# A change to a kernel

A Trainium2 kernel in raw Bass. Each change is traced through the code before it is run; then its result is given, and at the end why.

## The inputs

From the reference program:

~~~python
kernel_name = 'mk_gnn_resnorm_d2_gnn_r8_b2e21c'
~~~

The reference program's inputs, by name, type and shape:

~~~text
x: float32 [12500, 128]
src: int32 [212500]
dst: int32 [212500]
edge_type_8: int32 [212500]
edge_weight: float32 [212500]
L0_gnn_W_msg: float32 [128, 128]
L0_gnn_b_msg: float32 [128]
L0_gnn_W_out: float32 [128, 128]
L0_gnn_b_out: float32 [128]
L1_gnn_w1: float32 [8, 128, 128]
L1_gnn_sl1: float32 [128, 128]
L1_gnn_b1: float32 [128]
L1_gnn_w2: float32 [8, 128, 128]
L1_gnn_sl2: float32 [128, 128]
L1_gnn_b2: float32 [128]
~~~

## The kernel

This version passes the check below. Parts that the changes do not touch are left out, as marked.

~~~python
from contextlib import ExitStack
import concourse.bass as bass
from concourse import mybir
P = 128
F32 = mybir.dt.float32
I32 = mybir.dt.int32
ALU = mybir.AluOpType
ACT = mybir.ActivationFunctionType
AX = mybir.AxisListType.X
UNROLL = 4
RING = 2 * UNROLL
TPG = 8
HALF = TPG // 2
GROUP = TPG * P
ROWS = 104
# ... lines 16 to 25 stand in the diff
        self.u = u
        self.static = isinstance(s, int)
    def block(self, behind, count, first=0):
        if self.static and not 0 <= self.s + self.u - behind < count:
            return None
        return Block(self.s + (self.u - behind), first, self.u - behind)
    def group(self, q, per_step, count, first=0):
        g = self.s * per_step + (self.u * per_step + q)
        if self.static and not 0 <= g < count:
            return None
        return Block(g, first, self.u * per_step + q, RING)
def pipeline(eng, emit, steps, full):
    lo = -(-(full[0] + UNROLL) // UNROLL)
    hi = max(full[1] // UNROLL, lo)
    for s in range(lo * UNROLL):
        emit(At(s - s % UNROLL, s % UNROLL))
    if hi > lo:
        with eng.Fori(lo, hi) as i:
            for u in range(UNROLL):
                emit(At(i * UNROLL, u))
    for s in range(hi * UNROLL, steps):
        emit(At(s - s % UNROLL, s % UNROLL))
def need(eng, sem, value):
    if isinstance(value, int) and value <= 0:
        return
    eng.wait_ge(sem, value)
def build(nc, x, src, dst, edge_type, edge_weight, W_msg, b_msg, W_out, b_out,
          w1, sl1, b1, w2, sl2, b2, out):
    N, D = x.shape
    E = src.shape[0]
    R = w1.shape[0]
    assert D == P
    BLOCKS = -(-N // P)
    NP = BLOCKS * P
    TAIL = N - (BLOCKS - 1) * P
    GROUPS = -(-(-(-E // GROUP)) // RING) * RING
    EXTRA = -(-BLOCKS // RING) * RING
    SLOTS = -(-(GROUPS + EXTRA) // ROWS) * ROWS
    CHUNKS = SLOTS // ROWS
    assert GROUPS == 2 * ROWS and UNROLL % 2 == 0
    LAG = -(-(GROUPS // 2 * P - N) // P) + 1
    PAIR = RING // UNROLL
# ... lines 68 to 70 left out
    with ctx:
        def sb(name, shape, dt=F32):
            return ctx.enter_context(nc.sbuf_tensor(name, shape, dt))
        def sem(name):
            return ctx.enter_context(nc.semaphore(name))
        def ring_sems(name, n):
            return [sem(f"{name}{i}") for i in range(n)]
        msg_table = nc.dram_tensor("msg_table", (N, D), F32, kind="Internal").ap()
        rel_tables = [nc.dram_tensor(f"rel_table{i}", (NP * R, D), F32, kind="Internal").ap()
                      for i in range(2)]
        x1_dram = nc.dram_tensor("x1_dram", (NP, D), F32, kind="Internal").ap()
        agg = sb("agg", [P, NP + P])
        msg_index = sb("msg_index", [P, SLOTS, TPG], I32)
        rel_index = sb("rel_index", [P, SLOTS, TPG], I32)
        place = sb("place", [P, SLOTS, TPG])
        weight = sb("weight", [P, SLOTS, TPG])
        base_row = sb("base_row", [1, SLOTS], I32)
        unfit_sb = sb("unfit_sb", [1, 1], I32)
        ident = sb("ident", [P, P])
        columns = sb("columns", [P, P])
        ones = sb("ones", [P, P])
        eps = sb("eps", [P, 1])
        wm = sb("wm", [P, D])
        wo = sb("wo", [P, D])
        bo = sb("bo", [1, D])
        bm = sb("bm", [P, D])
# ... lines 97 to 100 left out
        rows = sb("rows", [P, RING, TPG, D])
# ... lines 102 to 113 left out
        raws = [[sb(f"raw0_{a}", [P, GROUP], F32 if a == "weight" else I32)
# ... lines 115 to 117 left out
        flt = [sb(f"flt_{a}", [P, GROUP]) for a in ("src", "rel", "place")]
        low = sb("low", [ROWS, CHUNKS])
        beyond = sb("beyond", [ROWS, 2])
        least = sb("least", [ROWS, 2])
        early = sb("early", [ROWS, 2])
        before = sb("before", [P, P])
        quads = rows[0:ROWS, 0:RING // 2, :, :].rearrange("p u t (n f) -> p (u t n) f", f=4)
        sorted_dram = nc.dram_tensor("sorted_edges", (SLOTS * GROUP, 4), F32,
                                     kind="Internal").ap()
# ... lines 127 to 133 left out
        bank = [ctx.enter_context(nc.psum_tensor(f"bank{i}", [P, 512], F32)) for i in range(8)]
        ps_tab = [bank[0], bank[1]]
        ps_edge = [bank[2], bank[3]]
        ps_a = bank[4]
        ps_t = [bank[6], bank[7]]
        ps_sheet = [bank[4], bank[5]]
        ps_columns = bank[5][:, 0:P]
        ps_bm = bank[5][:, P:P + D]
        s_const = sem("s_const")
        s_w = sem("s_w")
        s_raw = [ring_sems(f"s_raw{c}", 4) for c in range(2)]
        class LayoutSems:
            def __init__(self, name):
                self.clear = sem(f"{name}_clear")
                self.dve = sem(f"{name}_dve")
                self.flt = sem(f"{name}_flt")
                self.tr = sem(f"{name}_tr")
                self.te = sem(f"{name}_te")
                self.low = sem(f"{name}_low")
                self.cnt = sem(f"{name}_cnt")
                self.flag = sem(f"{name}_flag")
        lay, lay2 = LayoutSems("lay"), LayoutSems("lay2")
# ... lines 156 to 166 left out
        class NodeSems:
            def __init__(self, name, ln=False, table=False):
                if ln or not table or name == "msg":
                    self.xin = ring_sems(f"{name}_xin", UNROLL)
                    self.xuse = sem(f"{name}_xuse")
                if ln:
                    self.sums = sem(f"{name}_sums")
                    self.a = sem(f"{name}_a")
                    self.bn = sem(f"{name}_bn")
                    self.mv = sem(f"{name}_mv")
                    self.std = sem(f"{name}_std")
                    self.rstd = sem(f"{name}_rstd")
                    self.norm = sem(f"{name}_norm")
                    self.nst = ring_sems(f"{name}_nst", UNROLL)
                if table:
                    self.t = sem(f"{name}_t")
                    self.feat = sem(f"{name}_feat")
                    self.prod = sem(f"{name}_prod")
                    self.tabd = sem(f"{name}_tabd")
                    self.taba = sem(f"{name}_taba")
                    self.agg = sem(f"{name}_agg")
                    self.tst = ring_sems(f"{name}_tst", UNROLL)
        msg_sems = NodeSems("msg", table=True)
        node_sems = [NodeSems("n0", ln=True, table=True), NodeSems("n1", table=True),
                     NodeSems("n2", ln=True)]
        s_cut = sem("s_cut")
        s_pool_turn = sem("s_pool_turn")
        s_dve_turn = sem("s_dve_turn")
        s_zero = sem("s_zero")
        s_spread = sem("s_spread")
        class EdgeSems:
            def __init__(self, name):
                self.index = sem(f"{name}_index")
                self.rows = [ring_sems(f"{name}_rows{k}", 2) for k in range(RING)]
                self.hot = sem(f"{name}_hot")
                self.scaled = sem(f"{name}_scaled")
# ... lines 203 to 209 stand in the diff
        BATCHES = 8
        def load_edges(eng, c):
            if c:
                eng.wait_ge(lay.clear, 1)
            for k, a in enumerate((src, dst, edge_type, edge_weight)):
                left = min(E - c * ROWS * GROUP, ROWS * GROUP)
                full, part = divmod(left, GROUP)
                at, done = c * ROWS * GROUP, 0
                for m in ([full] if full == ROWS else [full // 16 * 16, full % 16]):
                    eng.dma_start(raws[c][k][done:done + m, :],
                                  a[at:at + m * GROUP].rearrange("(p n) -> p n", p=m)
                                  ).then_inc(s_raw[c][k], 16)
                    at, done = at + m * GROUP, done + m
                if part:
                    eng.dma_start(raws[c][k][done:done + 1, 0:part],
                                  a[at:at + part].rearrange("(p n) -> p n", p=1)
                                  ).then_inc(s_raw[c][k], 16)
        def load_sorted(eng):
            for c in range(CHUNKS):
                need(eng, lay2.tr, BATCHES * c)
                eng.dma_start(quads, sorted_dram[c * ROWS * GROUP:(c + 1) * ROWS * GROUP, :]
                              .rearrange("(p n) f -> p n f", p=ROWS)).then_inc(s_quads, 16)
        def dve_layout(sems, chunks, sorted_edges):
            link = [0]
            def linked(ins):
                ins.then_inc(sems.dve, 1)
                link[0] += 1
                nc.vector.wait_ge(sems.dve, link[0])
            if not sorted_edges:
                for k, empty in enumerate((0, int(NO_NODE), 0, 0)):
                    ins = nc.vector.memset(raws[1][k][96:ROWS, :], empty)
# ... lines 241 to 267 stand in the diff
            ins = nc.vector.tensor_copy(base_row[0:1, 0:chunks * ROWS],
                                        bank[0][0:1, 0:chunks * ROWS])
            if not sorted_edges:
                nc.vector.wait_ge(sems.cnt, 1)
                ins = nc.vector.tensor_scalar(unfit_sb[0:1, 0:1], bank[1][0:1, 0:1],
                                              float(E - GROUPS * GROUP), None, ALU.add)
            ins.then_inc(sems.flag, 1)
        def pe_layout(sems, chunks, sorted_edges):
# ... lines 276 to 285 stand in the diff
                            t = h * HALF + j
                            ins = nc.tensor.transpose(bank[batch % 8][:, j * ROWS:(j + 1) * ROWS],
                                                      a[:, t * P:(t + 1) * P],
                                                      ident[0:ROWS, 0:ROWS])
                        ins.then_inc(sems.tr, 1)
                        batch += 1
            need(nc.tensor, sems.te, batch)
            for c in range(chunks):
                ins = nc.tensor.matmul(bank[0][0:1, c * ROWS:(c + 1) * ROWS], low[:, c:c + 1],
                                       ident[0:ROWS, 0:ROWS], start=True, stop=True)
            ins.then_inc(sems.low, 1)
            if not sorted_edges:
                faults = [a[:, c:c + 1] for a in (beyond, early) for c in range(chunks)]
                for i, a in enumerate(faults):
                    ins = nc.tensor.matmul(bank[1][0:1, 0:1], a, ones[0:ROWS, 0:1], start=i == 0,
                                           stop=i == len(faults) - 1)
                ins.then_inc(sems.cnt, 1)
            nc.tensor.wait_ge(sems.flag, 1)
# ... lines 304 to 310 stand in the diff
                            a[:, c * ROWS:(c + 1) * ROWS, h * HALF:(h + 1) * HALF],
                            bank[batch % 8][:, 0:HALF * ROWS].rearrange("p (j g) -> p g j",
                                                                        j=HALF),
                            ACT.Copy).then_inc(sems.te, 1)
                        batch += 1
            nc.scalar.wait_ge(sems.te, batch)
        EP = max(d for d in range(1, P + 1) if E % d == 0)
        TILES = E // EP
        PARTS = -(-TILES // GROUP)
        while TILES % PARTS:
            PARTS += 1
        PT = TILES // PARTS
        def sync_sort(eng):
# ... lines 324 to 328 left out
            for n in range(2 * PARTS):
                need(eng, s_partuse, n)
                for k, a in enumerate((src, dst, edge_type, edge_weight)):
                    a = a.rearrange("(p t) -> p t", p=EP)
                    at = (n % PARTS) * PT
                    eng.dma_start(raw[k][0:EP, 0:PT], a[:, at:at + PT]).then_inc(s_part, 16)
            eng.wait_ge(s_dealt, 16 * TILES)
            load_sorted(eng)
            eng.wait_ge(lay2.tr, BATCHES * CHUNKS)
            eng.wait_ge(s_quads, 16 * CHUNKS)
        def dve_sort():
            v = nc.vector
            links = [0]
            def linked(ins):
                ins.then_inc(s_link, 1)
# ... lines 344 to 349 stand in the diff
            for n in range(2 * PARTS):
                deal = n >= PARTS
                v.wait_ge(s_part, 4 * 16 * (n + 1))
                for k in range(3):
                    ins = v.tensor_copy(flt[k][0:EP, 0:PT], raw[k][0:EP, 0:PT])
                linked(ins)
                linked(v.tensor_scalar(raw[0][0:EP, 0:PT], raw[1][0:EP, 0:PT], P.bit_length() - 1,
                                       None, ALU.logical_shift_right))
                if n == PARTS:
# ... lines 359 to 365 left out
                    v.sem_inc(s_start, 1)
                    v.wait_ge(s_start, 2)
                    linked(v.tensor_copy(sums[0:BLOCKS, 0, :], bank[2][0:BLOCKS, 0:P]))
                    v.sem_inc(s_start, 1)
                    v.wait_ge(s_start, 4)
                    linked(v.tensor_copy(fill[:, :], bank[3][:, 0:BLOCKS]))
                first, each = links[0], 7 if deal else 2
                with v.Fori(0, PT) as t:
                    step = [0]
                    def then(ins):
                        ins.then_inc(s_link, 1)
                        step[0] += 1
                        v.wait_ge(s_link, t * each + (first + step[0]))
# ... lines 379 to 381 left out
                    v.sem_inc(s_member, 1)
                    v.wait_ge(s_ranked, t + (n * PT + 1))
                    if deal:
# ... lines 385 to 394 left out
                        v.sem_inc(s_quad, 1)
# ... lines 396 to 401 left out
                v.sem_inc(s_partuse, 1)
        def pe_sort():
            p = nc.tensor
            for n in range(2 * PARTS):
                if n == PARTS:
# ... lines 407 to 410 left out
                    p.matmul(bank[3][:, 0:BLOCKS], sums[0:BLOCKS, 0, :],
                             before[0:BLOCKS, 0:BLOCKS], start=True, stop=True
                             ).then_inc(s_start, 1)
                with p.Fori(0, PT) as t:
                    p.wait_ge(s_member, t + (n * PT + 1))
                    p.matmul(bank[0][0:EP, 0:BLOCKS], before[0:EP, 0:EP], member[0:EP, :],
                             start=True, stop=True)
                    p.matmul(bank[1][:, 0:BLOCKS], ones[0:EP, :], member[0:EP, :],
# ... lines 419 to 424 stand in the diff
                pass_waits(g, s_pool_turn)
                g.indirect_dma_start(sorted_dram,
                                     bass.IndirectOffsetOnAxis(ap=slot[0:EP, :], axis=0),
                                     quad[0:EP, :], None).then_inc(s_dealt, 16)
        def pass_waits(eng, sem):
            eng.sem_inc(sem, 1)
        def rows_in(st):
            return TAIL if isinstance(st.b, int) and st.b == BLOCKS - 1 else P
        def span(st, n=P):
            if isinstance(st.b, int):
                return slice(st.b * P, st.b * P + n)
            return bass.ds(st.b * P, n)
# ... lines 437 to 448 stand in the diff
                k = step.u * PAIR + q
                last = Block(step.b * PAIR + (q - RING), first, k, RING)
                if isinstance(last.n, int) and last.n < 0:
                    continue
                for h in range(2):
                    nc.scalar.wait_ge(sems.rows[k][h], gathered(last))
            nc.scalar.activation(
                index[:, step.u, :],
                table_index[:, at_index(step.b * PAIR + lead, PAIR), :].rearrange(
                    "p g t -> p (g t)"), ACT.Copy).then_inc(sems.index, 1)
        def act_relu(layer, sems, st):
            if layer:
                return
            for h in range(2):
                nc.scalar.wait_ge(sems.scaled, st.n * 2 + (h + 1))
                v = rows[:, st.u, h * HALF:(h + 1) * HALF, :]
                nc.scalar.activation(v, v, ACT.Relu).then_inc(sems.relu, 1)
        def pool_gather(layer, sems, st, step):
            table = msg_table if layer == 0 else rel_tables[layer - 1]
            q = st.u % PAIR
            if q == 0:
                nc.gpsimd.wait_ge(sems.index, step.n + 1)
            need(nc.gpsimd, sems.prod, st.n - RING + 1)
            pass_waits(nc.gpsimd, s_pool_turn)
            for t in range(TPG):
                nc.gpsimd.indirect_dma_start(
                    rows[:, st.u, t, :], None, table,
# ... lines 476 to 481 stand in the diff
            nc.vector.tensor_tensor(
                out=onehot[:, k, :, :],
                in0=ps_columns.unsqueeze(1).to_broadcast([P, TPG, P]),
                in1=group_cols(place, st, lead).rearrange("p o t -> p (o t)").unsqueeze(2)
                .to_broadcast([P, TPG, P]),
# ... lines 487 to 499 stand in the diff
            base = nc.vector.value_load(base_row[0:1, at_index(st.b + lead)], min_val=0,
                                        max_val=N)
            nc.vector.wait_ge(sems.prod, st.n + 1)
            need(nc.vector, sems.added, st.n)
            window = agg[:, bass.ds(base, P)]
            nc.vector.tensor_tensor(out=window, in0=window, in1=ps_edge[k][:, 0:P],
                                    op=ALU.add).then_inc(sems.added, 1)
        def pe_group(layer, sems, st):
            k = st.u % 2
            nc.tensor.wait_ge(sems.hot, st.n + 1)
            need(nc.tensor, sems.added, st.n - 1)
            for h in range(2):
                if layer == 0:
                    nc.tensor.wait_ge(sems.relu, st.n * 2 + (h + 1))
                else:
                    nc.tensor.wait_ge(sems.rows[st.u][h], gathered(st))
                for j in range(HALF):
                    t = h * HALF + j
                    ins = nc.tensor.matmul(ps_edge[k][:, 0:P], rows[:, st.u, t, :],
                                           onehot[:, k, t, :], start=t == 0, stop=t == TPG - 1)
            ins.then_inc(sems.prod, 1)
        def edge_step(eng, layer, sems, at, groups, lead, first):
            steps = groups // PAIR
            if eng is nc.scalar:
                if at.static and at.s + at.u == 0:
                    for s in range(IDX_LEAD):
                        act_index(layer, sems, Block(s, first // PAIR, s), lead, first)
                ahead = at.block(-IDX_LEAD, steps, first // PAIR)
                if ahead is not None:
                    act_index(layer, sems, ahead, lead, first)
            for q in range(PAIR):
                st = at.group(q, PAIR, groups, first)
                if eng is nc.vector:
                    if st is not None:
                        dve_group(layer, sems, st, lead)
                    last = at.group(q - 1, PAIR, groups, first)
                    if last is not None:
                        dve_add(sems, last, lead)
                elif st is not None:
                    if eng is nc.scalar:
                        act_relu(layer, sems, st)
                    elif eng is nc.gpsimd:
                        pool_gather(layer, sems, st, at.block(0, steps, first // PAIR))
                    elif eng is nc.tensor:
                        pe_group(layer, sems, st)
        def edge_loop(eng, layer, sems, groups, lead, first):
            steps = groups // PAIR
            pipeline(eng, lambda at: edge_step(eng, layer, sems, at, groups, lead, first),
                     steps + (eng is nc.vector), (1, steps - IDX_LEAD))
        QUAD = 4
        SHEET = QUAD * P
        SHEETS = -(-N // SHEET)
        CUT = (N - (SHEETS - 1) * SHEET) // QUAD
# ... lines 553 to 559 stand in the diff
            r = parts(st)
            runs = [(0, r)] if r % 16 == 0 else [(0, r // 16 * 16), (r // 16 * 16, r)]
            for n, (p0, p1) in enumerate(runs):
                if p0 == p1:
                    continue
                far = dram[at_index(st.b * SHEET + p0 * QUAD, (p1 - p0) * QUAD), :].rearrange(
# ... lines 566 to 569 left out
        def load_sheet(eng, st):
            need(eng, msg_sems.xuse, st.n - UNROLL + 1)
            move_sheet(eng, st, sheet_in, x, True, msg_sems.xin)
        def message_table(eng):
            s = msg_sems
            def emit(at):
                st = at.block(0, SHEETS)
                if eng is nc.sync and st is not None:
                    eng.wait_ge(s.tabd, st.n + 1)
                    move_sheet(eng, st, sheet_out, msg_table, False, s.tst)
                    ahead = at.block(-UNROLL, SHEETS)
                    if ahead is not None:
                        load_sheet(eng, ahead)
                if eng is nc.tensor and st is not None:
                    r = parts(st)
                    eng.wait_ge(s.xin[st.u], loaded(st))
                    if r % 16:
                        eng.wait_ge(s_cut, 16)
                    need(eng, s.feat, st.n - 1)
                    for u in range(QUAD):
                        ins = eng.transpose(ps_t[st.u % 2][:, u * P:u * P + r],
                                            sheet_in[0:r, st.u, u * D:(u + 1) * D],
                                            ident[0:r, 0:r])
                    ins.then_inc(s.xuse, 1)
                if eng is nc.scalar and st is not None:
                    eng.wait_ge(s.xuse, st.n + 1)
                    need(eng, s.prod, st.n - 1)
                    w = slice(0, parts(st))
# ... lines 598 to 603 stand in the diff
                    need(eng, s.tst[st.u], loaded(st) - 16)
                    eng.tensor_copy(sheet_out[0:r, st.u, :], ps_sheet[st.u % 2][0:r, :]
                                    ).then_inc(s.tabd, 1)
                st = at.block(1, SHEETS)
                if eng is nc.tensor and st is not None:
                    r = parts(st)
                    eng.wait_ge(s.feat, st.n + 1)
                    need(eng, s.tabd, st.n - 1)
                    for u in range(QUAD):
                        ins = eng.matmul(ps_sheet[st.u % 2][0:r, u * D:(u + 1) * D],
# ... lines 614 to 622 stand in the diff
        def act_nodes(layer, stage):
            sems = node_sems[layer]
            st = stage(PRODUCTS[layer] + 1) if layer < 2 else None
            if st is not None:
                k = st.u % 2
                nc.scalar.wait_ge(sems.prod, st.n + 1)
                need(nc.scalar, sems.tst[st.u], loaded(st) - 16)
                nc.scalar.activation(tab[:, st.u, H:RD], ps_tab[1][:, :], ACT.Copy
                                     ).then_inc(sems.taba, 1)
                nc.scalar.activation(agg[:, span(st)], ps_t[k][:, P:2 * P], ACT.Identity,
                                     bias=br[layer][:, :]).then_inc(sems.agg, 1)
            st = stage(0)
            if st is not None:
                k = st.u % 2
                if layer == 1:
                    need(nc.scalar, sems.prod, st.n - 1)
                    nc.scalar.activation(feat[:, k, :], agg[:, span(st)], ACT.Relu
                                         ).then_inc(sems.feat, 1)
                else:
                    need(nc.scalar, sems.a, st.n - 1)
# ... lines 643 to 646 left out
            if st is not None:
                k = st.u % 2
                nc.scalar.wait_ge(sems.t, st.n + 1)
                need(nc.scalar, sems.prod, st.n - 1)
# ... lines 651 to 653 left out
            if st is not None and layer != 1:
                k = st.u % 2
                nc.scalar.wait_ge(sems.mv, st.n + 1)
                need(nc.scalar, sems.rstd, st.n - 1)
                nc.scalar.activation(std[:, k, :], mv[:, k, 1:2], ACT.Sqrt, bias=eps[:, :]
                                     ).then_inc(sems.std, 1)
        def pe_nodes(layer, stage):
            sems = node_sems[layer]
            st = stage(0) if layer != 1 else None
            if st is not None:
                k = st.u % 2
                nc.tensor.wait_ge(sems.sums, st.n + 1)
                need(nc.tensor, sems.xuse, st.n)
                if layer == 0:
                    nc.tensor.matmul(ps_a[:, 0:D], sums[:, k, :], wo[:, :], start=True,
                                     stop=False)
                    ins = nc.tensor.matmul(ps_a[:, 0:D], ones[0:1, :], bo[0:1, :],
                                           start=False, stop=True)
                else:
                    ins = nc.tensor.transpose(ps_a[:, 0:D], sums[:, k, :], ident[:, :])
                ins.then_inc(sems.a, 1)
            st = stage(2) if layer == 0 else None
            if st is not None:
                k = st.u % 2
                nc.tensor.wait_ge(sems.norm, st.n + 1)
                need(nc.tensor, sems.feat, st.n - 1)
# ... lines 680 to 693 left out
        def dve_nodes(layer, stage):
            sems = node_sems[layer]
            st = stage(PRODUCTS[layer] + 1) if layer < 2 else None
            if st is not None:
                nc.vector.wait_ge(sems.prod, st.n + 1)
                need(nc.vector, sems.tst[st.u], loaded(st) - 16)
                nc.vector.tensor_copy(tab[:, st.u, 0:H], ps_tab[0][:, :]).then_inc(sems.tabd, 1)
            st = stage(2) if layer != 1 else None
            if st is not None:
# ... lines 703 to 706 left out
                need(nc.vector, sems.nst[st.u], loaded(st) - 16)
                if layer == 0:
                    need(nc.vector, sems.t, st.n - UNROLL + 1)
# ... lines 710 to 713 left out
            if st is not None:
# ... lines 715 to 717 left out
                need(nc.vector, sems.norm, st.n - 1)
                nc.vector.scalar_tensor_tensor(
                    out=y[:, k, :], in0=ps_a[:, 0:D], scalar=0.0, in1=xin[:, st.u, :],
                    op0=ALU.max, op1=ALU.add).then_inc(sems.xuse, 1)
# ... lines 722 to 724 left out
                pass_waits(nc.vector, s_dve_turn)
                nc.vector.bn_aggr(mv[:, k, :], stats[:, k, :]).then_inc(sems.mv, 1)
        def sync_nodes(layer, stage):
            sems = node_sems[layer]
            st = stage(-LOAD_AHEAD) if layer != 1 else None
            if st is not None:
                r = rows_in(st) if layer == 0 else P
                need(nc.sync, sems.xuse, st.n - UNROLL + 1)
# ... lines 733 to 735 left out
            if st is not None:
                nc.sync.wait_ge(sems.tabd, st.n + 1)
                nc.sync.wait_ge(sems.taba, st.n + 1)
                table = rel_tables[layer].rearrange("(n r) d -> n (r d)", r=R)
                nc.sync.dma_start(table[span(st), :], tab[:, st.u, :]).then_inc(sems.tst[st.u], 16)
# ... lines 741 to 747 left out
        def node_step(eng, layer, at, lag):
            run = {nc.scalar: act_nodes, nc.tensor: pe_nodes, nc.vector: dve_nodes,
                   nc.sync: sync_nodes}.get(eng)
            if run is not None:
                run(layer, lambda j: at.block(lag + j, BLOCKS))
        def node_loop(eng, layer):
# ... lines 754 to 773 stand in the diff
        def tables_ready(eng, layer):
            if layer == 0:
                all_stored(eng, msg_sems.tst, SHEETS)
                need(eng, s_cut, 32 if CUT % 16 else 0)
            else:
                all_stored(eng, node_sems[layer - 1].tst)
        def layers(eng, unfit):
            def before_edges(layer):
                if eng is nc.gpsimd:
                    tables_ready(eng, layer)
                if eng is nc.vector and layer:
                    eng.wait_ge(node_sems[layer - 1].agg, BLOCKS)
# ... lines 786 to 790 left out
                    before_edges(layer)
                    before_nodes(layer)
                    fused_loop(eng, layer)
            with eng.If(unfit != 0):
# ... lines 795 to 804 stand in the diff
        def window_check(eng):
            eng.wait_ge(lay.flag, 1)
            return eng.value_load(unfit_sb[0:1, 0:1], min_val=0, max_val=GROUPS * GROUP)
        weights = (
            (wm[:, :], W_msg), (wo[:, :], W_out), (bo[:, :], b_out.unsqueeze(0)),
            (bm[:, :], b_msg.partition_broadcast(P)),
# ... lines 811 to 814 left out
        WEIGHTS = 16 * len(weights)
        @block.sync
        def _(eng):
            load_edges(eng, 0)
# ... lines 819 to 828 stand in the diff
        @block.gpsimd
        def _(eng):
            eng.iota(columns[:, :], [[1, P]], base=0, channel_multiplier=0,
                     allow_small_or_imprecise_dtypes=True)
            eng.iota(least[:, :], [[ROWS * P // 2, IN_ORDER]], base=P // 2 - LAG * P,
                     channel_multiplier=P // 2, allow_small_or_imprecise_dtypes=True)
            eng.memset(ones[:, :], 1.0)
            eng.memset(eps[:, :], LN_EPS)
            eng.memset(ident[:, :], 0.0).then_inc(s_const, 1)
            eng.wait_ge(s_const, 1)
            eng.affine_select(out=ident[:, :], in_=ident[:, :], compare_op=ALU.not_equal,
                              fill=1.0, base=0, pattern=[[-1, P]], channel_multiplier=1)
# ... lines 841 to 847 stand in the diff
            layers(eng, unfit)
        @block.vector
# ... lines 850 to 863 stand in the diff
            eng.tensor_copy(ps_columns, columns[:, :])
            eng.tensor_copy(ps_bm, bm[:, :]).then_inc(s_spread, 1)
            eng.wait_ge(s_spread, 1)
            layers(eng, unfit)
        @block.tensor
# ... lines 869 to 890 stand in the diff
        'L0_gnn_W_out', 'L0_gnn_b_out', 'L1_gnn_w1', 'L1_gnn_sl1', 'L1_gnn_b1', 'L1_gnn_w2',
        'L1_gnn_sl2', 'L1_gnn_b2']
def kernel(**inputs):
    import numpy as _np
# ... lines 895 to 909 left out
~~~

## The check

Each version is built for the chip and then run in the instruction-level simulator with its race detector on. The run must end, and the outputs must be finite and agree with the reference within bounds. A version can fail by a data race, a semaphore race, a deadlock, NaN or inf, wrong values, a read of memory that it has not written, or a refusal by the build. The simulator fills memory that was never written with NaN and refuses most reads of bytes that still belong to an earlier tile.

## Change 1, to the kernel above

~~~diff
--- before.py
+++ after.py
@@ -16,10 +16,11 @@
 NO_NODE = float(1 << 20)
 LN_EPS = 1e-5
 class Block:
-    def __init__(self, b, first, u, ring=UNROLL):
+    def __init__(self, b, first, u, ring=UNROLL, early=0):
         self.b = b
         self.n = b + first
         self.u = u % ring
+        self.early = early
 class At:
     def __init__(self, s, u):
         self.s = s
@@ -203,7 +204,12 @@
                 self.relu = sem(f"{name}_relu")
                 self.prod = sem(f"{name}_prod")
                 self.added = sem(f"{name}_added")
-        edge_main, edge_extra = EdgeSems("e"), EdgeSems("x")
+        edge_main = EdgeSems("e")
+        s_early = ring_sems("s_early", RING)
+        s_turned = sem("s_turned")
+        s_feat = sem("s_feat")
+        s_product = sem("s_product")
+        s_drained = sem("s_drained")
         block = ctx.enter_context(nc.Block())
         IN_ORDER = 2
         LOADS = [1, 3]
@@ -241,27 +247,31 @@
                 ins.then_inc(sems.clear, 1)
             f_src, f_rel, f_place = (a[0:ROWS, :] for a in flt)
             for c in range(chunks):
-                need(nc.vector, sems.tr, BATCHES * c)
                 if sorted_edges:
                     e_src, e_dst, e_type = (quads[:, :, f] for f in range(3))
                     nc.vector.wait_ge(s_quads, 16 * (c + 1))
                 else:
                     e_src, e_dst, e_type = (raws[c][f][0:ROWS, :] for f in range(3))
-                    for k in range(3):
-                        nc.vector.wait_ge(s_raw[c][k], 16 * LOADS[c])
+                    nc.vector.wait_ge(s_raw[c][0], 16 * LOADS[c])
+                need(nc.vector, sems.tr, BATCHES * c - 6)
+                nc.vector.tensor_copy(f_src, e_src).then_inc(sems.flt, 1)
+                if not sorted_edges:
+                    nc.vector.wait_ge(s_raw[c][1], 16 * LOADS[c])
                 linked(nc.vector.tensor_reduce(out=low[:, c:c + 1], in_=e_dst, axis=AX,
                                                op=ALU.min))
                 linked(nc.vector.tensor_scalar(low[:, c:c + 1], low[:, c:c + 1], float(N), None,
                                                ALU.min))
+                need(nc.vector, sems.tr, BATCHES * c - 4)
                 linked(nc.vector.tensor_scalar(f_place, e_dst, low[:, c:c + 1], None,
                                                ALU.subtract))
+                need(nc.vector, sems.tr, BATCHES * c - 2)
                 if not sorted_edges:
-                    linked(nc.vector.tensor_scalar(f_src, f_place, float(P), None, ALU.is_ge))
-                    linked(nc.vector.tensor_reduce(out=beyond[:, c:c + 1], in_=f_src, axis=AX,
+                    linked(nc.vector.tensor_scalar(f_rel, f_place, float(P), None, ALU.is_ge))
+                    linked(nc.vector.tensor_reduce(out=beyond[:, c:c + 1], in_=f_rel, axis=AX,
                                                    op=ALU.add))
                     linked(nc.vector.tensor_tensor(out=early[:, c:c + 1], in0=low[:, c:c + 1],
                                                    in1=least[:, c:c + 1], op=ALU.is_lt))
-                nc.vector.tensor_copy(f_src, e_src)
+                    nc.vector.wait_ge(s_raw[c][2], 16 * LOADS[c])
                 nc.vector.scalar_tensor_tensor(out=f_rel, in0=e_src, scalar=float(R), in1=e_type,
                                                op0=ALU.mult, op1=ALU.add).then_inc(sems.flt, 1)
             nc.vector.wait_ge(sems.low, 1)
@@ -276,10 +286,15 @@
             batch = 0
             for c in range(chunks):
                 e_weight = quads[:, :, 3] if sorted_edges else raws[c][3][0:ROWS, :]
-                nc.tensor.wait_ge(sems.flt, c + 1)
-                if not sorted_edges:
-                    nc.tensor.wait_ge(s_raw[c][3], 16 * LOADS[c])
-                for a in (flt[0][0:ROWS, :], flt[1][0:ROWS, :], flt[2][0:ROWS, :], e_weight):
+                links = 3 if sorted_edges else 6
+                for k, a in enumerate((flt[0][0:ROWS, :], flt[2][0:ROWS, :], flt[1][0:ROWS, :],
+                                       e_weight)):
+                    if k == 1:
+                        nc.tensor.wait_ge(sems.dve, links * c + 3)
+                    elif k < 3:
+                        nc.tensor.wait_ge(sems.flt, 2 * c + (1 if k == 0 else 2))
+                    elif not sorted_edges:
+                        nc.tensor.wait_ge(s_raw[c][3], 16 * LOADS[c])
                     for h in range(2):
                         need(nc.tensor, sems.te, batch - 7)
                         for j in range(HALF):
@@ -304,7 +319,7 @@
         def act_layout(sems, chunks):
             batch = 0
             for c in range(chunks):
-                for a in (msg_index, rel_index, place, weight):
+                for a in (msg_index, place, rel_index, weight):
                     for h in range(2):
                         nc.scalar.wait_ge(sems.tr, batch + 1)
                         nc.scalar.activation(
@@ -344,6 +359,7 @@
                 links[0] += 1
                 v.wait_ge(s_link, links[0])
             v.wait_ge(lay.te, BATCHES * IN_ORDER)
+            v.wait_ge(s_drained, 1)
             linked(v.memset(quads, 0.0))
             v.memset(quads[:, :, 1:2], NO_NODE).then_inc(s_blank, 1)
             linked(v.memset(fill[:, :], 0.0))
@@ -419,6 +435,9 @@
                              start=True, stop=True).then_inc(s_ranked, 1)
         def pool_sort():
             g = nc.gpsimd
+            for u in range(EARLY):
+                g.wait_ge(s_early[u], 16 * TPG)
+            g.sem_inc(s_drained, 1)
             g.wait_ge(s_blanked, 16 * CHUNKS)
             with g.Fori(0, TILES) as t:
                 g.wait_ge(s_quad, t + 1)
@@ -437,12 +456,13 @@
         def loaded(st):
             return (st.n - st.u + UNROLL) * (16 // UNROLL)
         IDX_LEAD = 3
+        EARLY = RING
         def group_cols(a, st, lead):
             return a[:, at_index(st.b + lead), :]
         def at_index(b, size=1):
             return slice(b, b + size) if isinstance(b, int) else bass.ds(b, size)
         def gathered(st):
-            return (st.n - st.u + RING) * (16 * HALF // RING)
+            return (st.n - st.u + RING * (1 - st.early)) * (16 * HALF // RING)
         def act_index(layer, sems, step, lead, first):
             table_index = msg_index if layer == 0 else rel_index
             for q in range(PAIR):
@@ -476,6 +496,51 @@
                     bass.IndirectOffsetOnAxis(
                         ap=index[:, step.u, q * TPG + t:q * TPG + t + 1], axis=0)
                 ).then_inc(sems.rows[st.u][t // HALF], 16)
+        def static_gather(layer, g):
+            u = g % RING
+            table, table_index = ((rel_tables[layer - 1], rel_index) if layer else
+                                  (x if g < EARLY else msg_table, msg_index))
+            n = layer * GROUPS + g
+            need(nc.gpsimd, edge_main.prod, n - RING + 1)
+            pass_waits(nc.gpsimd, s_pool_turn)
+            for t in range(TPG):
+                nc.gpsimd.indirect_dma_start(
+                    rows[:, u, t, :], None, table,
+                    bass.IndirectOffsetOnAxis(ap=table_index[:, g, t:t + 1], axis=0)
+                ).then_inc(s_early[u] if n < EARLY else edge_main.rows[u][t // HALF], 16)
+        def early_gathers():
+            nc.gpsimd.wait_ge(lay.te, 2)
+            for g in range(EARLY):
+                if g == RING // 2:
+                    nc.gpsimd.wait_ge(lay.te, BATCHES * IN_ORDER)
+                    nc.gpsimd.wait_ge(lay.flag, 1)
+                static_gather(0, g)
+        def pe_convert(g):
+            for h in range(2):
+                i = 2 * g + h
+                if h == 0:
+                    nc.tensor.wait_ge(s_early[g], 16 * TPG)
+                need(nc.tensor, s_feat, i - 1)
+                for j in range(HALF):
+                    ins = nc.tensor.transpose(ps_t[h][:, j * P:(j + 1) * P],
+                                              rows[:, g, h * HALF + j, :], ident[:, :])
+                ins.then_inc(s_turned, 1)
+            for h in range(2):
+                i = 2 * g + h
+                nc.tensor.wait_ge(s_feat, i + 1)
+                need(nc.tensor, edge_main.scaled, i - 1)
+                for j in range(HALF):
+                    ins = nc.tensor.matmul(ps_tab[h][:, j * D:(j + 1) * D],
+                                           sheet_feat[:, h, j * P:(j + 1) * P], wm[:, :],
+                                           start=True, stop=True)
+                ins.then_inc(s_product, 1)
+        def act_convert(g):
+            for h in range(2):
+                i = 2 * g + h
+                nc.scalar.wait_ge(s_turned, i + 1)
+                need(nc.scalar, s_product, i - 1)
+                nc.scalar.activation(sheet_feat[:, h, :], ps_t[h][:, :], ACT.Copy
+                                     ).then_inc(s_feat, 1)
         def dve_group(layer, sems, st, lead):
             k = st.u % 2
             need(nc.vector, sems.prod, st.n - 1)
@@ -487,13 +552,20 @@
                 op=ALU.is_equal).then_inc(sems.hot, 1)
             if layer == 0:
                 w = group_cols(weight, st, lead)
+                convert = st.early and st.b < EARLY
                 for h in range(2):
-                    nc.vector.wait_ge(sems.rows[st.u][h], gathered(st))
+                    if convert:
+                        nc.vector.wait_ge(s_product, st.b * 2 + (h + 1))
+                    else:
+                        nc.vector.wait_ge(sems.rows[st.u][h], gathered(st))
                     for j in range(HALF):
                         t = h * HALF + j
+                        product = ps_tab[h][:, j * D:(j + 1) * D]
                         ins = nc.vector.scalar_tensor_tensor(
-                            out=rows[:, st.u, t, :], in0=rows[:, st.u, t, :],
-                            scalar=w[:, 0, t:t + 1], in1=ps_bm, op0=ALU.mult, op1=ALU.add)
+                            out=rows[:, st.u, t, :],
+                            in0=product if convert else rows[:, st.u, t, :],
+                            scalar=w[:, 0, t:t + 1],
+                            in1=bm[:, :] if convert else ps_bm, op0=ALU.mult, op1=ALU.add)
                     ins.then_inc(sems.scaled, 1)
         def dve_add(sems, st, lead):
             k = st.u % 2
@@ -553,7 +625,8 @@
         assert N % QUAD == 0
         sheet_in = tab[:, :, 0:QUAD * D]
         sheet_out = tab[:, :, QUAD * D:2 * QUAD * D]
-        sheet_feat = rows[:, 0:2, 0:QUAD, :].rearrange("p k u n -> p k (u n)")
+        sheet_feat = raws[0][0].bitcast(F32).rearrange("p (k n) -> p k n", k=2)
+        ZERO = -(-(NP + P) // SHEETS)
         def parts(st):
             return CUT if isinstance(st.b, int) and st.b == SHEETS - 1 else P
         def move_sheet(eng, st, slot, dram, load, semaphores):
@@ -598,6 +671,9 @@
                     to, of = (a.rearrange("p (u n) -> p u n", u=QUAD)[:, :, w]
                               for a in (sheet_feat[:, st.u % 2, :], ps_t[st.u % 2][:, :]))
                     eng.activation(to, of, ACT.Copy).then_inc(s.feat, 1)
+                    piece = agg[:, st.b * ZERO:min((st.b + 1) * ZERO, NP + P)]
+                    eng.activation(piece, ones[:, 0:1].to_broadcast([P, piece.shape[1]]), ACT.Copy,
+                                   scale=0.0).then_inc(s_zero, 1)
                 if eng is nc.vector and st is not None:
                     r = parts(st)
                     eng.wait_ge(s.prod, st.n + 1)
@@ -614,9 +690,8 @@
                                          sheet_feat[:, st.u % 2, u * P:u * P + r], wm[:, :],
                                          start=True, stop=True)
                     ins.then_inc(s.prod, 1)
-            late = 1 if eng is nc.tensor else 0
-            early = UNROLL if eng is nc.sync else 0
-            pipeline(eng, emit, SHEETS + late, (late, SHEETS - 1 - early))
+            for n in range(SHEETS + (eng is nc.tensor)):
+                emit(At(n - n % UNROLL, n % UNROLL))
         PRODUCTS = (3, 0)
         LAST_STAGE = (4, 1, 2)
         LOAD_AHEAD = 2
@@ -754,20 +829,41 @@
             last = LOAD_AHEAD + LAST_STAGE[layer]
             pipeline(eng, lambda at: node_step(eng, layer, at, LOAD_AHEAD), BLOCKS + last,
                      (last, BLOCKS - 1))
+        def fused_edges(eng, layer, step):
+            first = layer * GROUPS
+            for q in range(PAIR):
+                g = step * PAIR + q
+                st = Block(g, first, g, RING, 1) if g < GROUPS else None
+                if eng is nc.gpsimd:
+                    if layer or g >= EARLY:
+                        static_gather(layer, g)
+                elif eng is nc.vector:
+                    if st is not None:
+                        dve_group(layer, edge_main, st, 0)
+                    if 0 < g <= GROUPS:
+                        dve_add(edge_main, Block(g - 1, first, g - 1, RING), 0)
+                elif st is None:
+                    continue
+                elif eng is nc.tensor:
+                    if layer == 0 and g == 0:
+                        pe_convert(0)
+                    if layer == 0 and g + 1 < EARLY:
+                        pe_convert(g + 1)
+                    pe_group(layer, edge_main, st)
+                elif eng is nc.scalar:
+                    if layer == 0 and g == 0:
+                        act_convert(0)
+                    if layer == 0 and g + 1 < EARLY:
+                        act_convert(g + 1)
+                    act_relu(layer, edge_main, st)
         def fused_loop(eng, layer):
-            def emit(at):
-                edge_step(eng, layer, edge_main, at, GROUPS, 0, layer * GROUPS)
-                if eng is nc.scalar:
-                    st = at.block(LAG, BLOCKS)
-                    if st is not None:
-                        done = at.s * 2 + (at.u * 2 + 1)
-                        if at.static:
-                            done = min(done, GROUPS)
-                        eng.wait_ge(edge_main.added, done + layer * GROUPS)
-                node_step(eng, layer, at, LAG)
             steps = GROUPS // PAIR if eng is nc.gpsimd else BLOCKS + LAG + LAST_STAGE[layer]
             for s in range(steps):
-                emit(At(s - s % UNROLL, s % UNROLL))
+                at = At(s - s % UNROLL, s % UNROLL)
+                fused_edges(eng, layer, s)
+                if eng is nc.scalar and at.block(LAG, BLOCKS) is not None:
+                    eng.wait_ge(edge_main.added, min(s * PAIR + 1, GROUPS) + layer * GROUPS)
+                node_step(eng, layer, at, LAG)
         def all_stored(eng, ring, blocks=BLOCKS):
             for u in range(UNROLL):
                 eng.wait_ge(ring[u], 16 * len(range(u, blocks, UNROLL)))
@@ -795,10 +891,11 @@
                 for layer in range(3):
                     before_edges(layer)
                     if eng is not nc.sync:
-                        edge_loop(eng, layer, edge_main, GROUPS, 0, layer * GROUPS)
-                        eng.wait_ge(edge_main.added, (layer + 1) * GROUPS)
-                        edge_loop(eng, layer, edge_extra, EXTRA, GROUPS, layer * EXTRA)
-                        eng.wait_ge(edge_extra.added, (layer + 1) * EXTRA)
+                        first = layer * (GROUPS + EXTRA)
+                        edge_loop(eng, layer, edge_main, GROUPS, 0, first)
+                        eng.wait_ge(edge_main.added, first + GROUPS)
+                        edge_loop(eng, layer, edge_main, EXTRA, GROUPS, first + GROUPS)
+                        eng.wait_ge(edge_main.added, first + GROUPS + EXTRA)
                     before_nodes(layer)
                     if eng is not nc.gpsimd:
                         node_loop(eng, layer)
@@ -819,10 +916,10 @@
             load_edges(eng, 1)
             for b in range(UNROLL):
                 load_sheet(eng, Block(b, 0, b))
+            message_table(eng)
             unfit = window_check(eng)
             with eng.If(unfit != 0):
                 sync_sort(eng)
-            message_table(eng)
             layers(eng, unfit)
             for ring in (node_sems[0].tst, node_sems[0].nst, node_sems[1].tst, node_sems[2].nst):
                 all_stored(eng, ring)
@@ -841,7 +938,7 @@
             eng.affine_select(out=before[:, :], in_=ones[:, :], compare_op=ALU.is_ge,
                               fill=0.0, base=-1, pattern=[[1, P]], channel_multiplier=-1
                               ).then_inc(s_const, 1)
-            eng.memset(agg[:, :], 0.0).then_inc(s_zero, 1)
+            early_gathers()
             unfit = window_check(eng)
             with eng.If(unfit != 0):
                 pool_sort()
@@ -850,14 +947,14 @@
         def _(eng):
             eng.wait_ge(s_const, 2)
             dve_layout(lay, IN_ORDER, False)
+            message_table(eng)
             unfit = window_check(eng)
             with eng.If(unfit != 0):
                 dve_sort()
                 dve_layout(lay2, CHUNKS, True)
                 eng.wait_ge(lay2.te, BATCHES * CHUNKS)
                 eng.wait_ge(lay2.flag, 1)
-            message_table(eng)
-            eng.wait_ge(s_zero, 1)
+            eng.wait_ge(s_zero, SHEETS)
             eng.wait_ge(lay.te, BATCHES * IN_ORDER)
             eng.wait_ge(s_w, WEIGHTS)
             eng.wait_ge(msg_sems.tabd, SHEETS)
@@ -869,22 +966,22 @@
         def _(eng):
             eng.wait_ge(s_const, 2)
             pe_layout(lay, IN_ORDER, False)
+            message_table(eng)
             unfit = window_check(eng)
             with eng.If(unfit != 0):
                 pe_sort()
                 pe_layout(lay2, CHUNKS, True)
             eng.wait_ge(s_w, WEIGHTS)
-            message_table(eng)
             layers(eng, unfit)
         @block.scalar
         def _(eng):
             for to, a in weights:
                 eng.dma_start(to, a).then_inc(s_w, 16)
             act_layout(lay, IN_ORDER)
+            message_table(eng)
             unfit = window_check(eng)
             with eng.If(unfit != 0):
                 act_layout(lay2, CHUNKS)
-            message_table(eng)
             eng.wait_ge(s_w, WEIGHTS)
             layers(eng, unfit)
 _INS = ['x', 'src', 'dst', 'edge_type_8', 'edge_weight', 'L0_gnn_W_msg', 'L0_gnn_b_msg',
~~~

### Trace

1. The diff, in order.
- `Block` gains `early=0`.
- `edge_extra` is dropped. `s_early[0..7]`, `s_turned`, `s_feat`, `s_product` and `s_drained` are added.
- `dve_layout` and `pe_layout` use the order src, place, rel, weight. `flt` takes two increments a chunk and the scratch moves to `f_rel`. `act_layout` follows that order.
- `dve_sort` waits for `s_drained`, and `pool_sort` signals it after `s_early`.
- `gathered` depends on `early`. `static_gather`, `early_gathers`, `pe_convert` and `act_convert` are new (rows, banks 6/7, banks 0/1, `sheet_feat`).
- `dve_group` reads `ps_tab` and `bm` for converted groups.
- `sheet_feat` moves from `rows` to `raws[0][0]`. ACT zeroes `agg` in pieces with `s_zero`. The message table is unrolled.
- `fused_edges` replaces `edge_step` in `fused_loop`. The unfit path uses `edge_main` for both loops.
- On four engines `message_table(eng)` moves before `window_check`. On PE it also moves before the wait for `s_w`.

2. Layout counts. The unsorted chunk has links reduce, min, place, is_ge, beyond, early: 6, with place the third. PE waits `links * c + 3`, which is 3 for c=0 and 9 for c=1. `flt` reaches 1 at the src copy and 2 at the rel write, then 3 and 4. PE waits 1, 2, 3, 4 for k=0 and k=2. Sorted chunks have 3 links. The counts agree.

3. Are the flt buffers overwritten too soon? For c=1 DVE needs `tr` 2 before `f_src`, 4 before `f_place` and 6 before `f_rel`. PE batches are src 0-1, place 2-3, rel 4-5, so each buffer has been transposed. The is_ge scratch in `f_rel` is consumed by a linked reduce before the final write. `s_raw[c][2]` is awaited before `e_type` is read. Closed.

4. `sheet_feat` on `raws[0][0]`: 1024 words a partition split into 2 x 512, the same as QUAD*P. The last readers of chunk 0 src are the copy and `scalar_tensor_tensor`, both behind `flt` 2. PE waits for that before batch 4. ACT has waited for every `tr` before its message table. Closed by `nc.scalar.wait_ge(sems.tr, batch + 1)`.

5. Early gathers. `lay.te` 2 means `msg_index[:, 0:104, :]` is written, so g=0..3 have offsets. For g=4..7 all 16 batches and `lay.flag` are awaited. The lines that place `raws[1]` are left out, but the wait covers the whole layout, so any alias on slots 4-7 is finished. Each `s_early[u]` gets 8 x 16 = 128, and the waiters ask for 128, the full count that the Trainium skill's DMA page requires.

6. Gather counts in the fused loop. With early=1, g=8 gives n=8, u=0: `gathered` = 8*8 = 64, four DMAs of 16. Layer 1, g=0: n=208, so 1664. Slot 0 has 26 gathers in layer 0, one on `s_early`, so 25*64=1600 plus the new 64 is 1664. The unfit path has first = 0 and n=0 gives 64, with none missing. Closed.

7. Conversion, traced. PE convert(0): waits for `s_early[0]`, turns halves 0 and 1, then products 1 and 2 after feat 1 and 2. Convert(1): transposes need feat 1 and 2, and products need feat 3 and 4 and `scaled` 1 and 2. ACT runs convert(0), convert(1), relu(0), so feat 3 and 4 do not depend on relu. DVE group 0 waits for product 1 and 2 and gives `scaled` 1 and 2. PE then reaches `pe_group(0)` with relu 1 and 2. At g=1, convert(2) needs `scaled` 3 and 4 from DVE group 1, which needs product 3 and 4, already made. The last conversion is g=7, made at g=6. No cycle. DVE overwrites `rows[:, g]` only after the product, which follows the transposes in PE order.

8. Does the last group get added? Steps number BLOCKS + LAG + last. BLOCKS + LAG is at least 105, so step 104 has g=208 and `dve_add` of 207 runs. Closed by `0 < g <= GROUPS`.

9. `agg` zeroing: ACT reads `ones[:, 0:1]`, behind `tr`, behind PE's `s_const` 2. DVE waits `s_zero` at SHEETS before the edge windows. Pieces of ZERO over SHEETS cover NP+P. Closed.

10. The weights in the moved message table. Writer of `wm`: ACT's `eng.dma_start(to, a).then_inc(s_w, 16)` for `(wm[:, :], W_msg)`. Reader: PE in `message_table`, `sheet_feat[:, st.u % 2, u * P:u * P + r], wm[:, :]`. Which wait lies between them? PE's program is now `eng.wait_ge(s_const, 2)`, `pe_layout`, `message_table`, `window_check`, the If, and only then `eng.wait_ge(s_w, WEIGHTS)`. Before the change that wait preceded `message_table`.

11. Could another path order it? PE waits inside the table are `s.xin` (x loads issued by SP), `s_cut` (a sheet DMA), `s.feat` (ACT) and `s.tabd` (DVE). ACT issues the weight DMAs but waits for `s_w` only after its own table. DVE too waits for `s_w` only after `message_table(eng)`. SP's printed program has no `s_w` wait before the table. In `pe_layout` the waits are `dve`, `flt`, `s_raw`, `te` and `flag`. `s_const` comes from Pool. `message_table` and `pe_layout` are printed whole between kernel and diff, so no hidden `s_w` wait sits inside them.

12. Does the ACT path suffice, since ACT issued the DMA before its activations? It gives issue order only. The Trainium skill's DMA page states that data has landed only once the full semaphore increment has arrived, and that nothing orders DMAs across the engines. So the feat signal says nothing about `wm`. The read at the first sheet (st.n=0, tile u=0) is unordered with the DMA write on every schedule, even if the bytes usually land long before.

13. Remaining places. `bm` in `dve_group` is read after DVE's `eng.wait_ge(s_w, WEIGHTS)`. `wm` in `pe_convert` is read after PE's late `s_w` wait. `ps_columns` and `ps_bm` in bank 5 are written after `tabd` reaches SHEETS. The sort memsets wait for `s_drained`. None adds a fault.

14. Weighing. Counts, buffers and the conversion chain close. The lost order between the weight DMA into `wm` and the first message-table matmul is certain and is met before the layers start. The race detector's report is the likely first failure. Forecast: a data race on `wm`.

Verdict before the run: it fails with a data race (chance of passing: 6 in 100).

### Result

The version failed with a data race.

~~~text
RaceCondition: Single-core race (core 0)
READ(wm) without proper synchronization with prior op WRITE(wm) that updates s_w to 16, but this READ only waited on s_w >= 0. The prior op is SDMA packets on HWDGE queue of Activation (qActDynamicHW) engines 0,1,2,3,4,5,6,7,8,9,10,11,12,13,14,15 (#0 on engine 0).
Prior Instruction I-60438 : ACT DMACopy out=[dt.float32@wm_set:[[128, 128], [1, 128]]] in=[dt.float32@in_L0_gnn_W_msg_dram_set:[[128, 128], [1, 128]]] queue=qActDynamicHW mode=Copy oob_is_err=True cce_op=AluOpType.bypass single_packet=False ant_dge_precooked=True  update:S[s_w]+=16
Current Instruction I-47019 :  PE Matmult wait:S[msg_feat]>=1 out=[dt.float32@bank4_set:[[512, 128], [1, 128]]] in=[dt.float32@wm_set:[[128, 128], [1, 128]], dt.float32@raw0_src_set:[[1024, 128], [1, 128]]] start_tensor_calc=True stop_tensor_calc=True tile_size=(128, 128) tile_position=(0, 0) 
~~~

## Trying a fix

Step 10 found this fault. `I-60438` is ACT's load of `wm`, which raises `s_w` to 16; `I-47019` is PE's `Matmult` into `bank4`, ordered only by `msg_feat` and with `s_w >= 0`. PE needs its full `WEIGHTS` wait before `message_table`; the other printed weight readers already follow theirs.

~~~diff
--- before.py
+++ after.py
@@ -967,4 +967,5 @@
             eng.wait_ge(s_const, 2)
             pe_layout(lay, IN_ORDER, False)
+            eng.wait_ge(s_w, WEIGHTS)
             message_table(eng)
             unfit = window_check(eng)
@@ -972,5 +973,4 @@
                 pe_sort()
                 pe_layout(lay2, CHUNKS, True)
-            eng.wait_ge(s_w, WEIGHTS)
             layers(eng, unfit)
         @block.scalar
~~~

The full `s_w` count now stands in PE's program before its first read of `wm`, and the same wait covers `pe_convert` and the later layers. ACT issues all the weight loads before `act_layout`, so the earlier wait cannot close a cycle, and no count changes. The remaining risk is a second fault that the first one hid, in the early gathers, the conversion or a buffer alias on a left-out line. The printed waits there close, so a pass is likely. Chance of passing: 82 in 100.

The patched version passed the check.

The run confirms that the moved wait orders the `wm` load before PE's message table and that no second fault showed in the check; the patched version was not run on a chip. The patch cures the fault. It gives up only the table's start before all weight loads have landed, since they share `s_w`. The rest of the change stays, and the printed code shows no other place to mend.

## Why change 1 failed

The deciding rule is in the Trainium skill's DMA page: data has landed only when the full semaphore increment has arrived. Before the change, PE's `eng.wait_ge(s_w, WEIGHTS)` stood between the `If` and `message_table(eng)` and protected the read. Without it, a read of stale weights is possible on a chip too. The long layout ahead of the read may make that rare, but nothing shown here measures it.

The trace in hindsight. Step 10 decided it by listing PE's new program order. Step 11 then closed the indirect paths, and step 12 gave the reason that issue by ACT does not help. These three steps hold.

Recounted: place is link 3 of 6; the `tr` thresholds for c=1 are 2, 4, 6; slot 0 reaches 25*64+64 = 1664.

Step 5 touches `raws[1]`, whose placement is left out. The patched version keeps the early gathers, the conversion chain, the `agg` zeroing and the layout counts, so the check found no fault in them on the path that it ran. It settles nothing about a chip.

To carry over. When a block of work is moved ahead of other code on one engine, list every operand it reads and confirm that a wait for the write of each operand, or an explicit drain of the engine that computed it, still comes first, on that engine or on an engine whose later signal it waits for; for a DMA like the weight loads here this is a wait for the full count. A signal from the engine that issued the DMA does not by itself stand in for that wait.
